# A change to a kernel

A Trainium2 kernel in Tile. Each change is traced through the code before it is run; then its result is given, and at the end why.

## The inputs

From the reference program:

~~~python
kernel_name = 'mk_flamingo_gated_d1_seqx_r4_f1fa02'
~~~

The reference program's inputs, by name, type and shape:

~~~text
x: float32 [4, 512, 512]
ctx_2048: float32 [4, 512, 512]
g_xattn: float32 [1]
g_ffn: float32 [1]
L0_xattn_ln_w: float32 [512]
L0_xattn_ln_b: float32 [512]
L0_xattn_wq: float32 [2048, 512]
L0_xattn_wq_scale: float32 []
L0_xattn_q_in_scale: float32 [512]
L0_xattn_wqx: float32 [2048, 512]
L0_xattn_wqx_scale: float32 []
L0_xattn_qx_in_scale: float32 [512]
L0_xattn_wk: float32 [1024, 512]
L0_xattn_wk_scale: float32 []
L0_xattn_k_in_scale: float32 [512]
L0_xattn_wv: float32 [1024, 512]
L0_xattn_wv_scale: float32 []
L0_xattn_v_in_scale: float32 [512]
L0_xattn_w_kv_x: float32 [2048, 512]
L0_xattn_qln_w: float32 [128]
L0_xattn_qln_b: float32 [128]
L0_xattn_kln_w: float32 [128]
L0_xattn_kln_b: float32 [128]
L0_xattn_qxln_w: float32 [128]
L0_xattn_qxln_b: float32 [128]
L0_xattn_kxln_w: float32 [128]
L0_xattn_kxln_b: float32 [128]
L0_xattn_wproj: float32 [512, 4096]
L0_xattn_proj_w_scale: float32 []
L0_xattn_proj_in_scale: float32 []
L0_xattn_proj_smooth: float32 [4096]
L0_ffn_w_gate_up: float32 [4096, 512]
L0_ffn_w_down: float32 [512, 2048]
~~~

## The kernel

This version passes the check below. Parts that the changes do not touch are left out, as marked.

~~~python
from contextlib import ExitStack
from functools import partial
import concourse.bass as bass
import concourse.tile as tile
from concourse import mybir
from concourse.masks import make_identity
from concourse._compat import with_exitstack
F32 = mybir.dt.float32
F16 = mybir.dt.float16
BF16 = mybir.dt.bfloat16
U16 = mybir.dt.uint16
AF = mybir.ActivationFunctionType
ALU = mybir.AluOpType
AX = mybir.AxisListType
PSUM = bass.MemoryType.PSUM
DRAM = bass.MemoryType.DRAM
B, S, H = 4, 512, 512
G, HPG, D = 8, 2, 128
NIC = H // 128
NT = S // 128
NCH = 2 * G * HPG
F = 2048
EPS = 1e-5
MAGIC = 1.5 * 2.0**23
ROUND7 = 1.5 * 2.0**30
# ... lines 26 to 32 stand in the diff
    "w1": [-100, -100, -100, -100, -100, -100, -100, -99, -99, -99, -99, -99, -95, -95, -87, -86],
    "a1": [-99, -98, -97, -96, -96, -96, -96, -88, -87, -86, -85, -85, -85, -85, -85, -85, -84, -84, -84,
        0, 1, 1, 2, 2, 2, 2, 2, 2, 3, 3, 5, 5, 5, 6, 7, 7, 7, 7, 8, 8],
    "w2": [-4, 0, 1, 2, 3, 6, 11, 11, 11, 15, 16, 16, 16, 17, 18, 20],
    "a2": [7, 7, 10, 13, 14, 14, 14, 15, 16, 17, 18, 20, 24, 26, 30, 30, 31, 31, 31, 33, 33, 34, 37, 41,
        41, 43, 43, 45, 45, 45, 47, 47, 53, 53, 53, 53, 54, 55, 57, 61],
    "a3": [55, 55, 55, 55, 55, 58, 58, 58, 60, 60, 60, 61, 63, 70, 70, 70, 70, 70, 70, 71, 73, 75, 75,
        75, 75, 75, 78, 80, 81, 84, 84, 84, 84, 84, 84, 87, 88, 92, 92, 93],
# ... lines 41 to 51 left out
    "early": {"4": [[0, [0, 16]]], "3": [[0, [16, 32]]], "2": [[1, [0, 32]]], "1": [[2, [0, 16]]], "0":
        [[2, [16, 32]]]},
    "tn": 2,
    "tt": [0, 1, 1, 1, 1, 1, 1, 2, 1, 2, 1, 2, 2, 1, 1, 0],
# ... lines 56 to 59 left out
    "vl": 3,
    "cp": [4, 5, 9, 10],
    "cl": "pppp",
}
class Ordered:
    on = [False]
    def __init__(self, tc, engine):
        self.tc, self.engine = tc, engine
    def __getattr__(self, name):
        f = getattr(self.engine, name)
# ... lines 70 to 89 left out
    wproj: bass.AP,
    wgu: bass.AP,
    wdn: bass.AP,
    out: bass.AP,
):
    nc = tc.nc
    cfg = PLAN
    v, sc, pe = [Ordered(tc, e) for e in (nc.vector, nc.scalar, nc.tensor)]
# ... lines 98 to 109 stand in the diff
    v.memset(mhalf4, -0.5)
    warm = const.tile([128, 1], F32, name="warm")
    sc.activation(warm, mhalf4[:, 0:1], AF.Exp)
    pp_p = ctx.enter_context(tc.tile_pool(name="pp_p", bufs=1, space=PSUM))
    keep = ctx.enter_context(ExitStack())
    xap = keep.enter_context(tc.tile_pool(name="xap", bufs=4))
    ptp = keep.enter_context(tc.tile_pool(name="ptp", bufs=3))
    attn = ctx.enter_context(ExitStack())
    pp_o = keep.enter_context(tc.tile_pool(name="pp_o", bufs=1, space=PSUM))
    zp = attn.enter_context(tc.tile_pool(name="zp", bufs=2))
    wfp = attn.enter_context(tc.tile_pool(name="wfp", bufs=4))
    def load_x(b):
        zs = []
        for tt in range(NT):
            xt = zp.tile([128, H], F32, name="xt", tag="xt", bufs=4)
            sy.dma_start(out=xt, in_=x[b * S + tt * 128 : b * S + tt * 128 + 128])
            zs.append(xt)
        return zs
    icol = const.tile([128, 4, NIC], F32, name="icol")
    sc.dma_start(out=icol, in_=in_cols)
    x_tiles = {0: load_x(0)}
    scl = const.tile([128, 8], F32, name="scl")
    sc.dma_start(out=scl[:, 0:6], in_=scales.broadcast_to((128, 6)))
    lnwb = const.tile([128, 2, NIC], F32, name="lnwb")
    sc.dma_start(out=lnwb, in_=ln_wb)
# ... lines 135 to 138 left out
    wf0 = [load_w(0, 0, ic, sc) for ic in range(NIC)]
    wb = const.tile([128, 2, 2, 384], F32, name="wb")
    sy.dma_start(out=wb, in_=qk_wb.broadcast_to((128, 2, 2, 384)))
    gt = const.tile([128, 2], F32, name="gt")
    sy.dma_start(out=gt, in_=gates.broadcast_to((128, 2)))
    smo = const.tile([128, NCH], F32, name="smo")
    sy.dma_start(out=smo, in_=smooth)
    tg = const.tile([128, 2], F32, name="tg")
    wmax = const.tile([128, 4], F32, name="wmax")
    rwmax = const.tile([128, 4], F32, name="rwmax")
    rs = const.tile([128, 4, NIC], F32, name="rs")
    lnq = const.tile([128, 2, 4, NIC], F32, name="lnq")
    sw = const.tile([128, 2, NIC, 3], F32, name="sw")
    swv = const.tile([128, 2, NIC], F32, name="swv")
    cs = const.tile([128, 4], F32, name="cs")
    rcs = const.tile([128, 4], F32, name="rcs")
    epsv = const.tile([128, 2, 2, 3], F32, name="epsv")
    rsm = const.tile([128, NCH], F32, name="rsm")
    psc = const.tile([128, 1], F32, name="psc")
# ... lines 158 to 160 left out
    def consts_first():
        m4 = const.tile([128, 4], F32, name="m4")
        v.tensor_reduce(m4, icol, AX.X, ALU.max)
        mt = pp_o.tile([128, S], F32, name="mt", tag="po", bufs=1)
        pe.transpose(mt[0:4, 0:128], m4, ident)
        v.reciprocal(rs, icol)
        yield
        mx = const.tile([4, 1], F32, name="mx4")
        v.tensor_reduce(mx, mt[0:4, 0:128], AX.X, ALU.max)
        v.tensor_scalar(rs, rs, 2.0**-8, None, ALU.mult)
        dg = const.tile([4, 4], F32, name="dg")
        v.tensor_scalar(dg, ident[0:4, 0:4], mx, None, ALU.mult)
        pe.matmul(mt[:, 128:132], ones[0:4, :], dg, start=True, stop=True)
        yield
        v.tensor_copy(wmax, mt[:, 128:132])
        yield
        v.reciprocal(rwmax, wmax)
        yield
        for dst, t in (
            (sw[:, 0, :, 0], 0),
            (sw[:, 0, :, 1], 0),
            (sw[:, 0, :, 2], 1),
            (swv[:, 0], 2),
        ):
            v.tensor_scalar(dst, icol[:, t], rwmax[:, t : t + 1], None, ALU.mult)
    def consts_ln():
        for i in range(2):
# ... lines 188 to 194 stand in the diff
        v.reciprocal(rsm, smo)
        v.tensor_scalar(cs, cs, 256.0, None, ALU.mult)
        v.tensor_tensor(psc, scl[:, 4:5], scl[:, 5:6], ALU.mult)
        v.reciprocal(rcs, cs)
        v.tensor_scalar(
            rsm[:, 0:16], rsm[:, 0:16], cs[:, 2:3], 2.0**-8, ALU.mult, ALU.mult
        )
        v.tensor_tensor(rcs, rcs, rcs, ALU.mult)
# ... lines 203 to 208 stand in the diff
    def consts_gates():
        sc.activation(tg, gt, AF.Tanh)
        v.tensor_scalar(psc, psc, tg[:, 0:1], 256.0, ALU.mult, ALU.mult)
    wsum = const.tile([128, 48], F32, name="wsum")
# ... lines 213 to 225 stand in the diff
            yield
            mv = sm.tile([128, NT, 2], F32, name="mv1")
            for tt in range(NT):
                st = sm.tile([128, 6], F32, name="st1")
                v.bn_stats(st, zs[tt])
                if tt:
                    v.bn_aggr(mv[:, tt - 1], st_)
                st_ = st
                yield
            v.bn_aggr(mv[:, NT - 1], st_)
            yield
            t2 = sm.tile([128, 5, NT], F32, name="t21")
            v.tensor_scalar(t2[:, 0], mv[:, :, 1], EPS, None, ALU.add)
            gp.tensor_tensor(t2[:, 1], t2[:, 0], mhalf4, ALU.pow)
            yield
            v.tensor_tensor(t2[:, 2], t2[:, 1], t2[:, 1], ALU.mult)
            yield
            v.tensor_tensor(t2[:, 2], t2[:, 2], mv[:, :, 1], ALU.mult)
            yield
            v.tensor_scalar(t2[:, 2], t2[:, 2], EPS, None, ALU.add)
            gp.tensor_tensor(t2[:, 3], t2[:, 2], mhalf4, ALU.pow)
            yield
            v.tensor_tensor(t2[:, 3], t2[:, 3], t2[:, 1], ALU.mult)
            yield
            v.scalar_tensor_tensor(t2[:, 4], mv[:, :, 0], -1.0, t2[:, 3], ALU.mult, ALU.mult)
            yield
            for tt in range(NT):
                r, m = t2[:, 3, tt : tt + 1], t2[:, 4, tt : tt + 1]
                if tt % 2 if b == 0 else tt in cfg["nv"]:
                    v.tensor_scalar(zs[tt], zs[tt], r, m, ALU.mult, ALU.add)
                else:
                    sc.activation(zs[tt], zs[tt], AF.Identity, scale=r, bias=m)
                if b:
                    yield
            if b == 0:
                yield
            pss, ybs, yhs = {}, {}, {}
            def turn_x(ic):
                if b == 0 and ic > 1:
                    ps = pp_s.tile([128, 2, S], F32, name="ps_s")[:, 0]
                else:
                    ps = pp_o.tile(
                        [128, S], F32, name="ps_t", tag="po" if b == 0 and ic else "rb", bufs=1
                    )
                for tt in range(NT):
                    pe.transpose(
                        ps[:, tt * 128 : tt * 128 + 128],
                        zs[tt][:, ic * 128 : ic * 128 + 128],
                        ident,
                    )
                pss[ic] = ps
            def scale(ic, ts=range(4)):
# ... lines 278 to 284 stand in the diff
                    w, o = lnq[:, 0, t, ic : ic + 1], lnq[:, 1, t, ic : ic + 1]
                    if ic == 1 if b == 0 else (ic * 4 + t + 16 * (b - 1)) in cfg["dv"]:
                        v.tensor_scalar(yb[:, t], pss[ic], w, o, ALU.mult, ALU.add)
                    else:
                        sc.activation(yb[:, t], pss[ic], AF.Identity, scale=w, bias=o)
                ybs[ic] = yb
            def clip(ic):
                v.tensor_scalar(ybs[ic], ybs[ic], -FP8_TOP, FP8_TOP, ALU.max, ALU.min)
            def nudge(ic):
                yh = yhs[ic] = ybs[ic].bitcast(F16)
                v.tensor_scalar(yh, ybs[ic], NUDGE, None, ALU.mult)
            def fp8(ic):
                yh = yhs[ic]
                yx = zp.tile([128, S], F16, name="yx", tag="yx", bufs=2)
                v.tensor_scalar(
                    t_[:, ic].bitcast(U16), yh[:, 0:3].bitcast(U16), ROUND7, ROUND7, ALU.add, ALU.subtract
                )
                v.tensor_scalar(
                    yx.bitcast(U16), yh[:, 3].bitcast(U16), ROUND7, ROUND7, ALU.add, ALU.subtract
                )
                sy.dma_start(out=qx_d[b][:, ic], in_=yx)
            todo = [(turn_x, ic) for ic in range(NIC)] if b == 0 else [(turn_x, 0)]
            none = lambda ic: None
            for ic in range(NIC + 1 if b else 0):
                early, late = [partial(scale, ts=ts) if ic < NIC else none for ts in ((0, 1), (2, 3))]
                turn = turn_x if ic + 1 < NIC else none
                todo += [(early, ic), (clip, ic - 1), (late, ic), (nudge, ic - 1), (turn, ic + 1), (fp8, ic - 1)]
# ... lines 312 to 318 left out
            for f, ic in todo:
                f(ic)
                yield
        def prep_cross():
            def load(b):
                t_ = xa[1, b] = xap.tile([128, NIC, 3, S], F16, name="xa")
                sy.dma_start(out=t_[:, :, 0], in_=qx_d[b])
                cf = []
                for ic in range(NIC):
                    c = zp.tile([128, S], F32, name="cf", tag="xt", bufs=4)
                    sy.dma_start(out=c, in_=ctxT[b, ic * 128 : ic * 128 + 128])
                    cf.append(c)
                return t_, cf
            for b in range(B):
                t_, cf = load(b)
                yield
                for ic in range(NIC):
                    sc.copy(t_[:, ic, 1], cf[ic])
                    (gp if cfg["cl"][ic] == "p" else v).tensor_tensor(t_[:, ic, 2], cf[ic], t_[:, ic, 1], ALU.subtract)
                    yield
        def prep_w(ty, g, wf, mul="v", low="v"):
            wq = wts[ty, g] = wqp.tile([128, NIC, 2, 512], F16, name="wq")
            ms = sm.tile([128, NIC, 3], F32, name="ms", bufs=2)
            def mean(ic):
                if mul == "s":
                    for s in range(3):
                        jk = zp.tile([128, 128], F32, name="jk", tag="jk", bufs=2)
                        sc.activation(
                            jk, wf[ic][:, s * 128 : s * 128 + 128], AF.Copy, accum_out=ms[:, ic, s : s + 1]
                        )
                    return
                v.tensor_reduce(
                    ms[:, ic],
                    wf[ic][:, 0:384].rearrange("p (s d) -> p s d", d=128),
                    AX.X,
                    ALU.add,
                    negate=True,
                )
            def shift(ic):
                v.scalar_tensor_tensor(
                    ms[:, ic], ms[:, ic], (-1.0 if mul == "s" else 1.0) / 128, sw[:, ty, ic], ALU.mult, ALU.mult
                )
            def scale(ic):
                w = wf[ic][:, 384:512]
                sc.activation(w, w, AF.Copy, scale=swv[:, ty, ic : ic + 1])
                for s in range(3):
                    w = wf[ic][:, s * 128 : s * 128 + 128]
                    a, m = sw[:, ty, ic, s : s + 1], ms[:, ic, s : s + 1]
                    if mul == "s":
                        sc.activation(w, w, AF.Identity, scale=a, bias=m)
                    else:
                        v.tensor_scalar(w, w, a, m, ALU.mult, ALU.add)
            def split(ic):
                sc.copy(wq[:, ic, 0], wf[ic])
                (gp if low == "p" else v).tensor_tensor(
                    wq[:, ic, 1], wf[ic], wq[:, ic, 0], ALU.subtract
                )
            steps = [(f, ic) for ic in range(NIC) for f in (mean, shift, scale, split)]
            if mul == "s":
                steps = [(f, ic) for f in (mean, shift) for ic in range(NIC)]
                steps += [(f, ic) for ic in range(NIC) for f in (scale, split)]
            for f, ic in steps:
                f(ic)
                yield
        class Block:
# ... lines 384 to 398 stand in the diff
                                tk = slice((pr * 2 + i) * 128, (pr * 2 + i + 1) * 128)
                                for t, h in terms:
                                    pe.matmul(
                                        self.ps[:, i, a:z],
                                        xt[:, ic, t, tk],
                                        wq[:, ic, h, a:z],
                                        start=(ic == 0 and (t, h) == terms[0]),
                                        stop=(ic == NIC - 1 and (t, h) == terms[-1]),
                                    )
            def proj_sq(self, i):
                for s in range(3):
                    jk = zp.tile([128, 128], F32, name="jk", tag="jk", bufs=2)
                    sc.activation(
                        jk,
                        self.ps[:, i, s * 128 : s * 128 + 128],
                        AF.Square,
                        accum_out=self.ss[:, 0, i, s : s + 1],
                    )
            def proj_var(self):
                ss = self.ss
                v.scalar_tensor_tensor(
                    ss[:, 1], ss[:, 0], 1.0 / 128, epsv[:, self.ty], ALU.mult, ALU.add
# ... lines 421 to 427 stand in the diff
                v.tensor_tensor(
# ... lines 429 to 435 stand in the diff
                for i in range(2):
                    for s in range(3):
                        yield
                        zz = z[:, i, s * 128 : s * 128 + 128]
                        v.scalar_tensor_tensor(
                            zz,
                            zz,
                            ss[:, 2, i, s : s + 1],
                            wb[:, 1, ty, s * 128 : s * 128 + 128],
                            ALU.mult,
                            ALU.add,
                        )
            def proj_split(self, z, low=None):
                hl = self.hl = zp.tile([128, 2, 2, 384], F16, name="hl", tag="hl", bufs=2)
                sc.copy(hl[:, :, 0], z)
                (low or gp).tensor_tensor(hl[:, :, 1], z, hl[:, :, 0], ALU.subtract)
            def proj_turn(self, pr):
                hl = self.hl
                sy.dma_start_transpose(
                    self.qk[:, pr * 2 : pr * 2 + 2].rearrange("p t c q -> p (t c) q"),
                    hl.rearrange("p i a b -> p (i a b)"),
                )
# ... lines 458 to 544 stand in the diff
            got = []
            def load():
                if todo:
                    got.append(load_w(*todo.pop(0), sc))
            load()
            yield
            load()
            yield
            for ty, g in groups:
                n = 0
                for _ in prep_w(ty, g, got, "v", cfg["l3"][g] if ty == 0 else "v"):
# ... lines 556 to 558 left out
                    if n % 4 in (3, 0):
                        yield
                del got[:NIC]
        def abs_sums():
            wt = None
            for i in range(49):
                if wt is not None:
                    sc.activation(wt, wt, AF.Abs, accum_out=wsum[:, i - 1 : i])
                if i < 48:
                    src = (wgu if i < 32 else wdn).rearrange("p a b -> p (a b)")
                    wt = zp.tile([128, 512], F32, name="wt", tag="xt", bufs=4)
                    sc.dma_start(out=wt, in_=src[:, i % 32 * 512 : i % 32 * 512 + 512])
                yield
        def run(gen):
            if gen is not None:
                for _ in gen:
                    pass
        order = [(0, int(cfg["ord"][i]), int(cfg["ord"][i + 1])) for i in range(0, len(cfg["ord"]), 2)]
        order += [(ty, g, b) for ty in range(2) for g in range(G - 2 * ty) for b in range(B) if (ty, g, b) not in order]
        order += [(1, g, b) for b in range(B) for g in range(G - 2, G)]
        blocks = {}
        def pair_block(k):
            m = k // 2
            if m not in blocks:
                blocks[m] = Block(*order[m])
            return blocks[m]
        n_steps = 2 * len(order)
        groups = [(ty, g) for ty in range(2) for g in range(G)]
        n_self = 2 * G * B
        def go(gen, n=1):
            for _ in range(n):
                next(gen, None)
        plan = {}
        def put(gen, point, n=1):
            plan.setdefault(point, []).append((gen, n))
        def background(point):
            for gen, n in plan.pop(point, ()):
                go(gen, n)
        units = {}
        prev, turn = [], []
        def together(a, b):
            a, b = iter(a), iter(b)
            live = True
# ... lines 602 to 660 stand in the diff
        go(a, 2)
        go(c)
        go(a)
        go(c)
        go(a)
        go(c)
        go(a)
        go(c, 2)
        go(a, 2)
        consts_ln()
        go(w)
        go(a)
        go(w)
        go(a)
        go(w)
        go(a)
        go(w, 2)
        go(a)
        go(w)
        go(a, 2)
        go(w)
        go(a, 4)
        go(w)
        go(a)
        run(w)
        go(a, 2)
        w1, w2 = [
            prep_w(0, g, [load_w(0, g, ic, sy) for ic in range(NIC)], cfg[f"m{g}"], cfg[f"l{g}"])
            for g in (1, 2)
        ]
        a1, a2, a3 = [prep_self(b) for b in range(1, B)]
        sc.activation(wb[:, :, :, 0:256], wb[:, :, :, 0:256], AF.Copy, scale=D**-0.5)
        blk, ps, ss, z = pair_block(0), {}, {}, {}
        def part(name, i=None):
# ... lines 695 to 706 stand in the diff
                blk.proj_sq(1)
            elif name == "H":
                blk.proj_vh(i)
            elif name == "V":
                blk.proj_var()
            elif name == "O":
                z[i] = blk.proj_out(i)
            elif name == "N":
                run(blk.proj_norm(z[i]))
            elif name == "S":
                blk.proj_split(z[i], v)
                blk.proj_turn(i)
        streams = dict(a=a, w1=w1, a1=a1, w2=w2, a2=a2, a3=a3)
        for k_, gen in streams.items():
            for point in cfg[k_]:
                put(gen, point)
        background(-100)
        for i, act in enumerate(cfg["anch"]):
            part(act[0], int(act[1]) if act[1:] else None)
            background(i - 99)
        blk.ps = blk.ss = None
        w, c = weights(groups[3:]), prep_cross()
        for point in cfg["w3"]:
            put(w, point)
        for s in range(20, n_steps):
            put(w, 5 * s + 3)
        for s in range(n_steps - 46, n_steps - 22, 4):
            put(w, 5 * s + 1)
        for b in range(B):
            s = 5 * (n_self - 10 + 3 * b)
            put(c, s - 1)
            for i in cfg["cp"]:
                put(c, s + i)
        w = abs_sums()
        for s in range(n_self + 4, n_steps):
            put(w, 5 * s + 3)
        consts_gates()
        wp = [None] * 3
        cats, early = {}, {}
        def load_cat(i):
            if i in (0, 1):
                pool, tag = wqp, "wq"
# ... lines 749 to 755 stand in the diff
                    ps, cats[t][:, c], wp[c // 12][:, c % 12], start=(c == 0), stop=(c == NCH - 1)
# ... lines 757 to 762 stand in the diff
            to_go = n_steps - s
            if to_go in (16, 12, 8):
                i = 4 - to_go // 4
                wp[i] = xap.tile([128, 12, H], F16, name="wp", tag="xa")
                n = min(12, NCH - 12 * i)
                gp.dma_start(out=wp[i][:, 0:n], in_=wproj[:, 12 * i : 12 * i + n])
            if to_go == 9:
                load_cat(0)
            if to_go == 6:
                load_cat(1)
            if to_go == 4:
                load_cat(2)
                ps = pp_p.tile([128, 2, 512], F32, name="ps_p", tag="pp")
                early.update({0: ps[:, 0], 1: ps[:, 1]})
            if to_go == 3:
                early[2] = pp_o.tile([128, 512], F32, name="ps_t", tag="rb", bufs=1)
            for i, chunks in cfg["early"].get(str(to_go), ()):
# ... lines 780 to 795 stand in the diff
        ffp = ph.enter_context(tc.tile_pool(name="ffp", bufs=1, side="right"))
        x1p = ph.enter_context(tc.tile_pool(name="x1p", bufs=2, side="right"))
        sm = ph.enter_context(tc.tile_pool(name="sm2", bufs=4, side="right"))
        stg = ph.enter_context(ExitStack())
        wtp = stg.enter_context(tc.tile_pool(name="wtp", bufs=cfg["wb"], side="right"))
        pj = ph.enter_context(tc.tile_pool(name="pj", bufs=2, space=PSUM, side="right"))
        pa = ph.enter_context(tc.tile_pool(name="pa", bufs=2, space=PSUM, side="right"))
        gu = ffp.tile([128, NIC, 2 * F], BF16, name="gu")
        dn = ffp.tile([128, F // 128, H], BF16, name="dn")
        ws_ = const.tile([128, 2], F32, name="ws_")
        th = const.tile([128, 2], F32, name="th")
        def scales_of_weights():
            tot = sm.tile([128, 2], F32, name="tot")
            v.tensor_reduce(tot[:, 0:1], wsum[:, 0:32], AX.X, ALU.add)
            v.tensor_reduce(tot[:, 1:2], wsum[:, 32:48], AX.X, ALU.add)
            pt_ = pj.tile([128, 2], F32, name="ptot", tag="pj")
            pe.matmul(pt_, ones, tot, start=True, stop=True)
            v.tensor_scalar(ws_[:, 0:1], pt_[:, 0:1], 1.0 / (2 * F * H), EPS, ALU.mult, ALU.max)
            v.tensor_scalar(ws_[:, 1:2], pt_[:, 1:2], 1.0 / (F * H), EPS, ALU.mult, ALU.max)
            v.reciprocal(th, ws_)
        loads = []
        def load_wt():
            i = len(loads)
            if i < 24:
# ... lines 820 to 823 left out
                sy.dma_start(out=wt, in_=src)
                loads.append(wt)
        def ternary(i):
# ... lines 827 to 830 left out
            sc.activation(wt, wt, AF.Copy, scale=th[:, k : k + 1], bias=MAGIC)
            yield
            v.tensor_scalar(wt, wt, MAGIC - 1, MAGIC + 1, ALU.max, ALU.min)
            if i % cfg["tn"] == 0:
                v.tensor_scalar(dst, wt, MAGIC, None, ALU.subtract)
            else:
                sc.activation(dst, wt, AF.Copy, bias=-MAGIC)
            yield
        x1s, nts, scs = {}, {}, {}
        def proj2(t):
            xt = x1p.tile([128, H], F32, name="xt2", bufs=3)
            sy.dma_start(out=xt, in_=x[t * 128 : t * 128 + 128])
            if t in early:
                ps = early[t]
            else:
                ps = pj.tile([128, H], F32, name="psj", tag="pj")
                proj2_mm(ps, t)
            x1 = x1p.tile([128, H], F32, name="x1", bufs=B * NT)
            v.scalar_tensor_tensor(x1, ps, psc, xt, ALU.mult, ALU.add)
            st = sm.tile([128, 6], F32, name="st2")
            v.bn_stats(st, x1)
            mv = sm.tile([128, 2], F32, name="mv2")
            v.bn_aggr(mv, st)
            t2 = sm.tile([128, 4], F32, name="t22")
            v.tensor_scalar(t2[:, 0:1], mv[:, 1:2], EPS, None, ALU.add)
# ... lines 856 to 883 left out
        tiles, terns = [], []
# ... lines 885 to 908 left out
        def gate_up(t):
            h = hp.tile([128, F], F32, name="h")
            s2 = scs[t]
            mx = sm.tile([128, 8], F32, name="mx")
# ... lines 913 to 941 left out
        def down(t, ht):
            ps = pj.tile([128, H], F32, name="psd", tag="pj")
# ... lines 944 to 996 left out
def kernel(**inputs):
# ... lines 998 to 1004 left out
    for i, a in enumerate(_layout(inputs)):
        a = _np.ascontiguousarray(a)
        arrays[f"in_{i}_dram"] = a
        args.append(nc.dram_tensor(f"in_{i}_dram", a.shape, _mybir.dt.from_np(a.dtype), kind="ExternalInput").ap())
    for i, (shape, dtype) in enumerate(_OUTS):
        dt = _mybir.dt.from_np(_np.dtype(dtype))
        args.append(nc.dram_tensor(f"out_{i}_dram", shape, dt, kind="ExternalOutput").ap())
# ... lines 1012 to 1016 left out
~~~

## The check

Each version is built for the chip and then run in the instruction-level simulator with its race detector on. The run must end, and the outputs must be finite and agree with the reference within bounds. A version can fail by a data race, a semaphore race, a deadlock, NaN or inf, wrong values, a read of memory that it has not written, or a refusal by the build. The simulator fills memory that was never written with NaN and refuses most reads of bytes that still belong to an earlier tile. Tile gives a tile its slot at its first write; tiles of one tag take their slots in the order in which the code first writes them, while other ready work may be reordered; a deadlock over slots is found when the kernel is built.

## Change 1, to the kernel above

~~~diff
--- before.py
+++ after.py
@@ -26,7 +26,8 @@
 FP8_TOP = 448.0 / 256.0
 NUDGE = 1.0 + 2.0**-14
 KVX_SCALE = 2.0**8
-LN_P_SCALE = 15 * 0.6931471805599453
+SHIFT_UP = 1.0 + 2.0**-10
+LN_P_SCALE = 14 * 0.6931471805599453
 PLAN = {
     "a": [-100, -100, -100, -100, -100, -100, -100, -100, -100, -100, -100, -100, -100, -100, -100, -100,
         -100, -100, -100, -100, -100, -100, -100, -100],
@@ -98,12 +99,19 @@
     gp, sy = nc.gpsimd, nc.sync
     const = ctx.enter_context(tc.tile_pool(name="const", bufs=1))
     dram = ctx.enter_context(tc.tile_pool(name="dram", bufs=1, space=DRAM))
-    cat_d = [dram.tile([NT, 128, NCH, 128], F16, name=f"cat_d{b}") for b in range(B)]
+    cat_d = [dram.tile([S, NCH, 128], F16, name=f"cat_d{b}") for b in range(B)]
+    rsm_d = dram.tile([NCH, 128], F32, name="rsm_d")
     qx_d = [dram.tile([128, NIC, S], F16, name=f"qx_d{b}") for b in range(B)]
     ident = const.tile([128, 128], F32, name="ident")
     make_identity(nc, ident)
     ones = const.tile([128, 128], F32, name="ones")
     v.memset(ones, 1.0)
+    ident16 = const.tile([128, 128], F16, name="ident16")
+    v.tensor_copy(ident16, ident)
+    ones16 = const.tile([128, 128], F16, name="ones16")
+    v.memset(ones16, 1.0)
+    lnp = const.tile([128, 1], F32, name="lnp")
+    v.memset(lnp, LN_P_SCALE)
     mhalf = const.tile([128, 2, 3], F32, name="mhalf")
     v.memset(mhalf, -0.5)
     mhalf4 = const.tile([128, NT], F32, name="mhalf4")
@@ -188,7 +196,7 @@
             v.tensor_tensor(
                 lnq[:, i], rs, lnwb[:, i : i + 1].broadcast_to((128, 4, NIC)), ALU.mult
             )
-    def consts_rest():
+    def consts_rest(load_rsr):
         for dst, t in ((sw[:, 1, :, 0], 3), (sw[:, 1, :, 1], 3)):
             v.tensor_scalar(dst, icol[:, t], rwmax[:, t : t + 1], None, ALU.mult)
         v.tensor_tensor(cs, wmax, scl[:, 0:4], ALU.mult)
@@ -203,6 +211,13 @@
         v.tensor_scalar(
             rsm[:, 16:32], rsm[:, 16:32], 2.0**-8 / KVX_SCALE, None, ALU.mult
         )
+        rt = pp_o.tile([128, S], F32, name="rt", tag="po", bufs=1)
+        pe.transpose(rt[0:NCH, 0:128], rsm, ident)
+        rr = const.tile([NCH, 128], F32, name="rr")
+        v.tensor_copy(rr, rt[0:NCH, 0:128])
+        sy.dma_start(out=rsm_d, in_=rr)
+        for i in range(2):
+            load_rsr(i)
         for ty, s, t in ((0, 0, 0), (0, 1, 0), (0, 2, 1), (1, 0, 3), (1, 1, 3)):
             for i in range(2):
                 v.tensor_scalar(epsv[:, ty, i, s : s + 1], rcs[:, t : t + 1], EPS, None, ALU.mult)
@@ -213,13 +228,24 @@
     with attn as ph:
         wqp = ph.enter_context(tc.tile_pool(name="wqp", bufs=4))
         qkp = ph.enter_context(tc.tile_pool(name="qkp", bufs=3))
-        vp = ph.enter_context(tc.tile_pool(name="vp", bufs=4))
+        n_blocks = [0]
+        vp = ph.enter_context(tc.tile_pool(name="vp", bufs=1))
+        v_tiles = [vp.tile([128, NT, 260], F16, name=f"vv{i}") for i in range(4)]
+        for t in v_tiles:
+            gp.memset(t[:, :, 256:258], 1.0)
         ep = ph.enter_context(tc.tile_pool(name="ep", bufs=4))
         cp = ph.enter_context(tc.tile_pool(name="cp", bufs=2))
         sm = ph.enter_context(tc.tile_pool(name="sm", bufs=4))
         pp_s = ph.enter_context(tc.tile_pool(name="pp_s", bufs=2, space=PSUM))
         xa = {}
         wts = {}
+        rsr = {}
+        def load_rsr(i):
+            rsr[i] = cp.tile([128, 8, 128], F32, name="rsr", bufs=2)
+            sy.dma_start(
+                out=rsr[i].rearrange("p c d -> p (c d)"),
+                in_=rsm_d[8 * i : 8 * i + 8].rearrange("c (o d) -> o (c d)", o=1).broadcast_to((128, 1024)),
+            )
         def prep_self(b):
             t_ = xa[0, b] = xap.tile([128, NIC, 3, S], F16, name="xa")
             zs = x_tiles.pop(b, None) or load_x(b)
@@ -278,7 +304,7 @@
                 if ts[0]:
                     yb = ybs[ic]
                 elif b == 0 and ic == 2:
-                    yb = ep.tile([128, 4, S], BF16, name="yb", tag="p16", bufs=2)
+                    yb = ep.tile([128, 4, S], BF16, name="yb", tag="e", bufs=2)
                 else:
                     yb = zp.tile([128, 4, S], BF16, name="yb", tag="yb", bufs=2)
                 for t in ts:
@@ -384,15 +410,16 @@
             def __init__(self, ty, g, b):
                 self.ty, self.g, self.b = ty, g, b
                 self.qk = qkp.tile([128, NT, 6, 128], F16, name="qk")
-                self.v = vp.tile([128, NT, 2, 128], F16, name="vv")
-            def proj_mm(self, pr, together):
+                self.v = v_tiles[n_blocks[0] % 4]
+                n_blocks[0] += 1
+            def proj_mm(self, pr, groups):
                 xt, wq = xa[self.ty, self.b], wts[self.ty, self.g]
                 if self.ty == 0:
                     parts = [(0, 256, 0), (256, 384, 1), (384, 512, 2)]
                     parts = [(a, z, ((t, 0), (t, 1))) for a, z, t in parts]
                 else:
                     parts = [(0, 256, ((0, 0), (0, 1))), (256, 512, ((1, 0), (1, 1), (2, 0)))]
-                for tiles in ((0, 1),) if together else ((0,), (1,)):
+                for tiles in groups:
                     for a, z, terms in parts:
                         for ic in range(NIC):
                             for i in tiles:
@@ -421,7 +448,7 @@
                 )
                 gp.tensor_tensor(ss[:, 2], ss[:, 1], mhalf, ALU.pow)
             def proj_vh(self, pr):
-                sc.copy(self.v[:, pr * 2 : pr * 2 + 2, 0], self.ps[:, :, 384:512])
+                sc.copy(self.v[:, pr * 2 : pr * 2 + 2, 128:256], self.ps[:, :, 384:512])
             def proj_out(self, pr):
                 ty, ps = self.ty, self.ps
                 z = zp.tile([128, 2, 384], F32, name="z", tag="z", bufs=3)
@@ -429,7 +456,7 @@
                     z, ps[:, :, 0:384], wb[:, 0, ty : ty + 1].broadcast_to((128, 2, 384)), ALU.mult
                 )
                 vt = self.v[:, pr * 2 : pr * 2 + 2]
-                v.tensor_tensor(vt[:, :, 1], ps[:, :, 384:512], vt[:, :, 0], ALU.subtract)
+                v.tensor_tensor(vt[:, :, 0:128], ps[:, :, 384:512], vt[:, :, 128:256], ALU.subtract)
                 return z
             def proj_norm(self, z):
                 ty, ss = self.ty, self.ss
@@ -458,87 +485,99 @@
         class Unit:
             def __init__(self, blk, j):
                 self.blk, self.j = blk, j
-                self.ps, self.es = [], []
-                self.pt = ptp.tile([128, NT, 2 * NT, 128], F16, name="pt")
-                self.nm = sm.tile([128, 3, NT], F32, name="nm", bufs=6)
-            def scores(self, pr):
-                qk, j, nm = self.blk.qk, self.j, self.nm
-                ps = pp_s.tile([128, 2, S], F32, name="ps_s")
+                self.pt = ptp.tile([128, 2, 2, NT, 256], F16, name="pt")
+                self.ob = cp.tile([128, NT, 128], BF16, name="ob")
+                self.ps, self.dg, self.po, self.e = {}, {}, {}, {}
+            def scores(self, h):
+                qk, j = self.blk.qk, self.j
+                ps = self.ps[h] = pp_s.tile([128, NT, 256], F32, name="ps_s")
+                for t in range(NT):
+                    for n, (kc, qc) in enumerate(((2, j), (2, j + 3), (5, j))):
+                        pe.matmul(
+                            ps[:, t],
+                            qk[:, t, kc],
+                            qk[:, 2 * h : 2 * h + 2, qc],
+                            start=(t % 2 == 0 and n == 0),
+                            stop=False,
+                            skip_group_check=True,
+                        )
+            def top(self, h):
+                self.mx = sm.tile([128, 256], F32, name="mx", bufs=2)
+                v.tensor_reduce(self.mx, self.ps[h].rearrange("p t q -> p q t"), AX.X, ALU.max)
+            def top_turn(self):
+                self.mt = pp_o.tile([128, 2, 128], F32, name="mt", tag="rb", bufs=1)
                 for i in range(2):
-                    t = pr * 2 + i
-                    pe.matmul(ps[:, i], qk[:, t, j], qk[:, :, 2], start=True, stop=False)
-                    pe.matmul(ps[:, i], qk[:, t, j], qk[:, :, 5], start=False, stop=False)
-                    pe.matmul(ps[:, i], qk[:, t, j + 3], qk[:, :, 2], start=False, stop=True)
-                n2 = nm[:, 0, pr * 2 : pr * 2 + 2]
-                v.tensor_reduce(n2, ps, AX.X, ALU.max, negate=True)
-                self.ps.append(ps)
-            def shift(self, pr):
-                n2 = self.nm[:, 0, pr * 2 : pr * 2 + 2]
-                v.tensor_scalar(n2, n2, LN_P_SCALE, None, ALU.add)
-            def exps(self, pr):
-                nm, ps = self.nm, self.ps[pr]
+                    pe.transpose(self.mt[:, i], self.mx[:, i * 128 : i * 128 + 128], ident)
+            def shift(self, h):
+                nm = sm.tile([128, 2, 2], F32, name="nm", bufs=4)
+                v.tensor_reduce(nm[:, 0], self.mt, AX.X, ALU.max, negate=True)
+                v.scalar_tensor_tensor(nm[:, 1], nm[:, 0], SHIFT_UP, nm[:, 0], ALU.mult, ALU.min)
+                dg = self.dg[h] = sm.tile([128, 2, 128], F16, name="dg", bufs=2)
                 for i in range(2):
-                    qt = pr * 2 + i
-                    e = ep.tile([128, S], F32, name="e")
-                    sc.activation(
-                        e, ps[:, i], AF.Exp, bias=nm[:, 0, qt : qt + 1], accum_out=nm[:, 1, qt : qt + 1]
+                    v.tensor_scalar(dg[:, i], ident16, nm[:, 1, i : i + 1], None, ALU.mult)
+            def shift_mm(self, h):
+                ps, dg = self.ps[h], self.dg.pop(h)
+                for i in range(2):
+                    pe.matmul(
+                        ps[:, 2 * i : 2 * i + 2],
+                        ones16,
+                        dg.rearrange("p (o i) q -> p o (i q)", o=1).broadcast_to((128, 2, 256)),
+                        start=False,
+                        stop=True,
+                        skip_group_check=True,
                     )
-                    self.es.append(e)
-            def split(self, pr, low):
-                p16 = ep.tile([128, 2, 2, S], F16, name="p16", bufs=2)
+            def exps(self, h):
+                e = self.e[h] = ep.tile([128, NT, 256], F32, name="e", bufs=2)
+                sc.activation(e, self.ps.pop(h), AF.Exp, bias=lnp)
+                sc.copy(self.pt[:, h, 0], e)
+            def low(self, h, engine):
+                e = self.e.pop(h)
                 for i in range(2):
-                    e = self.es[pr * 2 + i]
-                    sc.copy(p16[:, i, 0], e)
-                    low.tensor_tensor(p16[:, i, 1], e, p16[:, i, 0], ALU.subtract)
-                sy.dma_start_transpose(
-                    self.pt[:, pr * 2 : pr * 2 + 2].rearrange("p t c q -> p (t c) q"),
-                    p16.rearrange("p i a b -> p (i a b)"),
-                )
-            def recip(self):
-                v.reciprocal(self.nm[:, 2], self.nm[:, 1])
-            def recip_store(self):
-                self.rd = dram.tile([1, S], F32, name="rd", bufs=4)
-                sc.dma_start(out=self.rd.rearrange("o (t p) -> p (o t)", p=128), in_=self.nm[:, 2])
-            def recip_row(self):
-                self.rbs = cp.tile([128, S], F32, name="rbs", bufs=2)
-                sc.dma_start(out=self.rbs, in_=self.rd.broadcast_to((128, S)))
-            def pv(self):
-                blk, pt, nm = self.blk, self.pt, self.nm
-                po = pp_o.tile([128, S], F32, name="po", bufs=1)
-                n = 0
-                for tt in range(NT):
-                    for vh, phl in ((0, 0), (0, 1), (1, 0)):
-                        pe.matmul(
-                            po,
-                            blk.v[:, tt, vh],
-                            pt[:, :, phl * NT + tt],
-                            start=(n == 0),
-                            stop=(n == 3 * NT - 1),
-                        )
-                        n += 1
-                self.po = po
-            def evac(self):
-                blk = self.blk
+                    t = slice(2 * i, 2 * i + 2)
+                    engine.tensor_tensor(self.pt[:, h, 1, t], e[:, t], self.pt[:, h, 0, t], ALU.subtract)
+            def pv(self, h):
+                vv, pt = self.blk.v, self.pt
+                po = self.po[h] = pp_o.tile([128, 2, 132], F32, name="po", tag="po", bufs=1)
+                for i in range(2):
+                    q = slice(i * 128, i * 128 + 128)
+                    for t in range(NT):
+                        for n, (pl, a, z) in enumerate(((0, 128, 257), (0, 0, 128), (1, 128, 257))):
+                            pe.matmul(
+                                po[:, i, 0 : z - a],
+                                pt[:, h, pl, t, q],
+                                vv[:, t, a:z],
+                                start=(t == 0 and n == 0),
+                                stop=(t == NT - 1 and n == 2),
+                                skip_group_check=True,
+                            )
+            def evac(self, h):
+                blk, po = self.blk, self.po.pop(h)
                 c = blk.ty * 16 + blk.g * 2 + self.j
-                ob = cp.tile([128, S], BF16, name="ob")
-                v.scalar_tensor_tensor(ob, self.po, rsm[:, c : c + 1], self.rbs, ALU.mult, ALU.mult)
+                r = sm.tile([128, 2], F32, name="r", bufs=4)
+                v.reciprocal(r, po[:, :, 128])
                 yield
+                for i in range(2):
+                    v.scalar_tensor_tensor(
+                        self.ob[:, 2 * h + i], po[:, i, 0:128], r[:, i : i + 1], rsr[c // 8][:, c % 8], ALU.mult, ALU.mult
+                    )
+                    yield
+            def quant(self):
+                ob = self.ob
                 v.tensor_scalar(ob, ob, -FP8_TOP, FP8_TOP, ALU.max, ALU.min)
                 yield
-                oh = cp.tile([128, S], F16, name="oh")
+                oh = self.oh = cp.tile([128, NT, 128], F16, name="oh")
                 v.tensor_scalar(oh, ob, NUDGE, None, ALU.mult)
                 yield
-                oq = oh
                 v.tensor_scalar(
                     oh.bitcast(U16), oh.bitcast(U16), ROUND7, ROUND7, ALU.add, ALU.subtract
                 )
-                self.oq = oq
+                yield
             def store(self):
                 blk = self.blk
                 c = blk.ty * 16 + blk.g * 2 + self.j
                 sc.dma_start(
-                    out=cat_d[blk.b][:, :, c].rearrange("t p q -> p t q"),
-                    in_=self.oq.rearrange("p (t q) -> p t q", q=128),
+                    out=cat_d[blk.b][:, c].rearrange("(t p) d -> p t d", p=128),
+                    in_=self.oh,
                 )
         def weights(groups):
             todo = [(ty, g, ic) for ty, g in groups for ic in range(NIC)]
@@ -602,59 +641,70 @@
             while live:
                 live = next(a, 0) is None
                 live = (next(b, 0) is None) or live
-        def proj(k):
+        def proj(k, groups=((0,), (1,))):
             blk = pair_block(k)
-            if k == 1:
-                blk.ps = pp_s.tile([128, 2, 512], F32, name="ps_s")
-            else:
-                blk.ps = pp_p.tile([128, 2, 512], F32, name="ps_p", tag="pp")
-            blk.ss = sm.tile([128, 3, 2, 3], F32, name="ss")
-            blk.proj_mm(k % 2, k == 0)
+            if 0 in groups[0]:
+                if k == 1:
+                    blk.ps = pp_s.tile([128, 2, 512], F32, name="ps_s")
+                else:
+                    blk.ps = pp_p.tile([128, 2, 512], F32, name="ps_p", tag="pp")
+                blk.ss = sm.tile([128, 3, 2, 3], F32, name="ss")
+            blk.proj_mm(k % 2, groups)
             return blk, k % 2
+        halves = []
         def step(s, k):
             u = units[s] = Unit(blocks[s // 2], s % 2) if s >= 0 else None
             p = prev.pop() if prev else None
+            norm = iter(())
             if turn:
                 turn.pop()()
-            if p:
-                p[0].proj_sq(0)
-                p[0].proj_sq(1)
-                p[0].proj_vh(p[1])
-            if s >= 2:
-                units[s - 2].recip_row()
-            if s >= 3:
-                units.pop(s - 3).store()
-            if s >= 1:
-                units[s - 1].recip()
-            background(5 * s)
-            if u:
-                u.scores(0)
-            if p:
-                p[0].proj_var()
-            if u:
-                u.shift(0)
-                u.exps(0)
-                u.split(0, v if s >= n_steps - cfg['vl'] else gp)
-            if p:
-                z = p[0].proj_out(p[1])
-            background(5 * s + 1)
-            if s >= 1:
-                units[s - 1].recip_store()
-            if u:
-                u.scores(1)
-                u.shift(1)
-                u.exps(1)
-                u.split(1, v if s >= n_steps - cfg['vl'] else gp)
-            if s >= 2:
-                units[s - 2].pv()
-            background(5 * s + 2)
-            together(p[0].proj_norm(z) if p else (), units[s - 2].evac() if s >= 2 else ())
-            background(5 * s + 3)
-            if 0 <= k < n_steps:
-                prev.append(proj(k))
+            for h in range(2):
+                n = 2 * s + h
+                before = units[(n - 1) // 2] if n >= 1 else None
+                two = units[(n - 2) // 2] if n >= 2 else None
+                if before:
+                    before.exps((n - 1) % 2)
+                    before.low((n - 1) % 2, v if s >= n_steps - cfg["vl"] else gp)
+                if h == 0:
+                    if p:
+                        p[0].proj_sq(1)
+                        p[0].proj_vh(p[1])
+                elif 0 <= k < n_steps:
+                    pair_block(k).proj_sq(0)
+                background(5 * s + 2 * h)
+                if u:
+                    u.scores(h)
+                if h == 0 and p:
+                    z = p[0].proj_out(p[1])
+                    p[0].proj_var()
+                    norm = p[0].proj_norm(z)
+                if u:
+                    u.top(h)
+                if two:
+                    two.pv(n % 2)
+                if u:
+                    u.top_turn()
+                if h == 0:
+                    background(5 * s + 1)
+                go(norm, 3)
+                if u:
+                    u.shift(h)
+                if 0 <= k < n_steps:
+                    proj(k, ((h,),))
+                if u:
+                    u.shift_mm(h)
+                if h:
+                    background(5 * s + 3)
+                together(norm if h else iter([]), two.evac(n % 2) if two else ())
+                if h and two:
+                    run(two.quant())
+                    two.store()
+                    units.pop((n - 2) // 2)
             if p:
                 p[0].proj_split(z)
                 turn.append(partial(p[0].proj_turn, p[1]))
+            if 0 <= k < n_steps:
+                prev.append((pair_block(k), k % 2))
             background(5 * s + 4)
         Ordered.on[0] = True
         a, w, c = prep_self(0), prep_w(0, 0, wf0, "v", "p"), consts_first()
@@ -695,12 +745,13 @@
             if name == "P":
                 if i == 2:
                     prev.append(proj(2))
+                    prev[0][0].proj_sq(0)
                 else:
-                    proj(i)
+                    proj(i, ((0, 1),) if i == 0 else ((0,), (1,)))
                     ps[i], ss[i] = blk.ps, blk.ss
                 return
             if name == "R":
-                return consts_rest()
+                return consts_rest(load_rsr)
             blk.ps, blk.ss = ps[i], ss[i]
             if name == "Q":
                 blk.proj_sq(0)
@@ -749,7 +800,9 @@
             else:
                 pool, tag = (ptp, "pt") if (i - 2) % 4 else (xap, "xa")
             cats[i] = pool.tile([128, NCH, 128], F16, name="cat", tag=tag)
-            sy.dma_start(out=cats[i], in_=cat_d[i // NT][i % NT])
+            sy.dma_start_transpose(
+                cats[i], cat_d[i // NT][i % NT * 128 : i % NT * 128 + 128].rearrange("t c d -> t (c d)")
+            )
         def proj2_mm(ps, t, chunks=range(NCH)):
             for c in chunks:
                 pe.matmul(
@@ -757,6 +810,8 @@
                 )
         for s in range(n_steps):
             Ordered.on[0] = cfg["p0"] <= s < n_steps - 3
+            if s in (36, 68):
+                load_rsr(s // 32 + 1)
             if s == 3:
                 step(-1, 6)
             step(s, s + 3 if s < 3 else s + 4)
@@ -780,16 +835,16 @@
                 proj2_mm(early[i], i, range(*chunks))
         for point in sorted(plan):
             background(point)
-        units[n_steps - 1].recip()
-        units[n_steps - 2].recip_row()
-        units[n_steps - 1].recip_store()
-        units[n_steps - 1].recip_row()
-        units[n_steps - 3].store()
-        for s in (n_steps - 2, n_steps - 1):
-            units[s].pv()
-            run(units[s].evac())
-            units[s].store()
-            for i, chunks in cfg["early"].get(str(n_steps - 2 - s), ()):
+        last = units[n_steps - 1]
+        last.exps(1)
+        last.low(1, v)
+        for h in range(2):
+            last.pv(h)
+            run(last.evac(h))
+        run(last.quant())
+        last.store()
+        for to_go in (0, -1):
+            for i, chunks in cfg["early"].get(str(to_go), ()):
                 proj2_mm(early[i], i, range(*chunks))
         Ordered.on[0] = False
     with ExitStack() as ph:
~~~

### Trace

1. Diff in order.
 - Constants: `SHIFT_UP` is new and `LN_P_SCALE` uses 14.
 - `cat_d` is now [S, NCH, 128]; `rsm_d`, `ident16`, `ones16` and `lnp` are added.
 - `consts_rest` transposes `rsm` into `rt` (PSUM tag "po"), stores it, and loads `rsr`.
 - `vp` holds four fixed V tiles, with `gp.memset` on columns 256:258.
 - `yb` of b 0, ic 2 uses tag "e".
 - `proj_mm` takes groups; `proj_vh` and `proj_out` use new V columns.
 - `Unit` is rewritten: keys on partitions, a max through `mt` (tag "rb", bufs=1), the shift added by matmul, and the row sum from the ones column.
 - `step` is reordered, `cats` load by DMA transpose, and the tail is rewritten.

2. Scores. `ps_s` is [128, 4, 256] fp32, 4 KiB, two banks; tiles t=0,1 share the first and t=2,3 the second. `start=(t % 2 == 0 and n == 0)` clears the first bank at t=0. At t=1, n=0 there is no start, the bits of those columns are clear, and the write overwrites; n=1,2 add. t=2 and t=3 repeat this in the second bank. The Trainium skill's PSUM page gives exactly this idiom: `first_mm` only on the first matmul in a bank, with disjoint columns. `shift_mm` writes `ps[:, 2*i:2*i+2]`, 512 columns in one bank, without start, so it adds. Sound.

3. Does the shift land on the right query? `mx` is [keys in a tile, 256 queries]; its two transposes give `mt[q, i, key]`; the max over X gives nm[q, i]. `dg[:, i]` is diagonal, and `ones16.T @ dg` spreads nm[q, i] over all key rows. The fp16 rounding is per query, and the same shifted exponent feeds numerator and sum, so it cancels. Exponents peak near 16384, inside fp16.

4. PV. `po` is [128, 2, 132] fp32, 1056 bytes, one bank. For i=0 the start clears, twelve matmuls follow, and column 128 gathers hi and lo times one. For i=1 the start clears bits only, and group 0 is complete with its data kept. `vv[:, t, 128:257]` reads column 256, written by `gp.memset(t[:, :, 256:258], 1.0)`. Columns 0:256 come from `proj_vh` and `proj_out`. Initialised.

5. `rsr` has bufs=2. `load_rsr(2)` at s=36 takes the slot of `rsr[0]`; groups 0 to 3 of ty 0 fill 32 units, and a unit is evacuated one step later, so the last use is near step 32 unless the hidden `ord` pulls group 4 or later ahead. `load_rsr(3)` at 68 replaces `rsr[1]`, last used near 64. No clash in the printed order.

6. Tag "e": `yb` of 4 x 512 bf16 is 4096 bytes, and `e` of 4 x 256 fp32 is 4096 bytes. Removing `p16` frees two 4 KiB slots, and `rbs` to `rsr` adds 4 KiB. Growth is small.

7. Tag "rb", bufs=1. Before the change its printed users were the `ps_t` of `turn_x` and `early[2]`. Now every `top_turn` writes `mt` there, twice a step. Can a `ps_t` be alive across a `top_turn`? The stream points settle this. For b≥1 the calls run: 1 load, 4 bn_stats, 1 last aggregate, 6 for t2, 4 normalisations, making 16; then todo. Dropping empty entries gives turn0, early0, late0, turn1, early1, clip0, late1, nudge0, turn2, fp8_0, early2, clip1, late2, nudge1, turn3 and so on, 24 items. The total of 40 equals the length of each of `a1`, `a2` and `a3`, so the mapping fits although the filtering lines are left out.

8. First trip, `a1`: call 20 is turn1 at point 0, call 21 early1 at point 1, call 23 late1 at point 2. In step 0:
 - `background(0)` writes `ps_t`;
 - `u.top_turn()` for h=0 needs the same slot, which is freed only after late1;
 - late1 is issued at `background(5 * s + 2 * h)` with h=1.

 Before that come `u.shift(0)` on Vector (reads `mt`), `shift_mm`, and `before.exps(0)` on Scalar. So mt waits for late1, and in program order late1 stands behind shift on Vector or behind exps on Scalar. That is a cycle if each engine keeps code order.

9. Is code order kept? `Ordered.on[0] = cfg["p0"] <= s < n_steps - 3` decides. `p0` and the body of `Ordered` are left out. With ordering off, late1 has its inputs ready and may run ahead, freeing the slot. So step 8 alone depends on `p0`, and later trips need checking.

10. `a2`: calls 17 to 19 are turn0, early0, late0 at point 31 = 5*6+1, between `top_turn` and `shift` of step 6. There `ps_t` waits for `mt`, whose reader `shift` comes later on Vector. A Vector share of early0 or late0 would stand in front of it; `dv` is left out. Call 20 is turn1 at 33, and late1 is call 23 at 37 = 5*7+2. Step 7, h=0 runs `top_turn` and `shift` in between, and `exps(0)` precedes `background(37)`. The same cycle, on either engine.

11. `a3`: call 20, turn1, at 71 = 5*14+1; early1 at 73; late1 at 75. In step 14, h=1 `top_turn` and `shift(1)` precede `background(73)`. `shift(1)` waits for `mt`, which waits for early1 and late1. A Vector share stands behind `shift(1)`; a Scalar late1 at `background(75)` stands behind `exps(1)`, issued at the top of step 15. turn2 at 75, early2 at 78, late2 at 81 span steps 15 and 16 likewise. Only a `p0` beyond about 16 of 128 steps would leave all these unordered.

12. `early[2]` also has tag "rb". Its first write is at to_go 1, after the last step's `top_turn`, so the slot is free after the last `shift`.

13. Tail: `exps(1)`, `low(1, v)`, then `pv(h)` and `evac(h)` alternate on the single "po" slot; `exps(0)` ran in the final step. `quant` and `store` precede the final early chunks. `cat` by transpose gives [d, c, token], as `proj2_mm` wants: fp16, 128 rows.

14. Weighing. Numbers, banks and initialisation hold. The single "rb" slot is held by `ps_t` over one or more `top_turn` calls while its releasing reads are issued behind consumers of `mt`. With per-engine ordering on in any of steps 0 to 16, the forecast is a slot deadlock found at the build. The doubt lies in the unprinted `p0` and `Ordered` body.

Verdict before the run: it deadlocks (chance of passing: 36 in 100).

### Result

The version read memory that it had not written, or went out of bounds.

~~~text
RuntimeError: Attempt to read data for sbuf tensor xa_433 (id: 89) accessed memory that's uninitialized
~~~

## Trying a fix

The message names `xa_433`, an activation tile, read by a projection before it was written; no step found this. `proj(k)` used to follow `background(5 * s + 3)`. The change's `proj(k, ((h,),))` issues the first half at h=0, after points 5s and 5s+1 only, yet it reads all four `ic` chunks. `a1` has 40 calls; late3 to the last `fp8` stand at 7 and 8. Step 1 projects k=4, block 2, likely the first of b=1, so it reads `t_[:, 3]` before `fp8(3)` writes it. `a3` ends at 92 and 93, in step 18, with the same slip likely for b=3; `weights` advances at 5s+3 too. A repair must put each operand's writes before the first half. Moving these points to 5s+1 keeps the split projection; `a2` already ends at 61 = 5*12+1.

~~~diff
--- before.py
+++ after.py
@@ -34,10 +34,10 @@
     "w1": [-100, -100, -100, -100, -100, -100, -100, -99, -99, -99, -99, -99, -95, -95, -87, -86],
     "a1": [-99, -98, -97, -96, -96, -96, -96, -88, -87, -86, -85, -85, -85, -85, -85, -85, -84, -84, -84,
-        0, 1, 1, 2, 2, 2, 2, 2, 2, 3, 3, 5, 5, 5, 6, 7, 7, 7, 7, 8, 8],
+        0, 1, 1, 2, 2, 2, 2, 2, 2, 3, 3, 5, 5, 5, 6, 6, 6, 6, 6, 6, 6],
     "w2": [-4, 0, 1, 2, 3, 6, 11, 11, 11, 15, 16, 16, 16, 17, 18, 20],
     "a2": [7, 7, 10, 13, 14, 14, 14, 15, 16, 17, 18, 20, 24, 26, 30, 30, 31, 31, 31, 33, 33, 34, 37, 41,
         41, 43, 43, 45, 45, 45, 47, 47, 53, 53, 53, 53, 54, 55, 57, 61],
     "a3": [55, 55, 55, 55, 55, 58, 58, 58, 60, 60, 60, 61, 63, 70, 70, 70, 70, 70, 70, 71, 73, 75, 75,
-        75, 75, 75, 78, 80, 81, 84, 84, 84, 84, 84, 84, 87, 88, 92, 92, 93],
+        75, 75, 75, 78, 80, 81, 84, 84, 84, 84, 84, 84, 87, 88, 91, 91, 91],
     "w3": [21, 22, 23, 23, 23, 25, 26, 31, 33, 43],
     "anch": ["P0", "Q0", "P1", "H0", "R", "V0", "H1", "O0", "Q1", "N0", "V1", "S0", "O1", "N1", "S1", "P2"],
@@ -781,5 +781,5 @@
             put(w, point)
         for s in range(20, n_steps):
-            put(w, 5 * s + 3)
+            put(w, 5 * s + 1)
         for s in range(n_steps - 46, n_steps - 22, 4):
             put(w, 5 * s + 1)
~~~

The lists keep 40 calls each, and all chunks are now written before the first half in steps 1 and 18. Late3 of `a1` moves ahead of `shift(0)`, which releases tag "rb" earlier in code order. Weight calls keep their number per step. Risks are the unprinted `w3` and `ord`, which could hide another operand written too late, and a slot cycle from the earlier weight calls. The failed run had got past the build, so a pass is more likely than not. Chance of passing: 66 in 100.

The patched version read memory that it had not written, or went out of bounds.

~~~text
RuntimeError: Attempt to read data for sbuf tensor wq_1831 (id: 263) accessed memory that's uninitialized
~~~

### A second try, on top of the first

The first fault is gone; the patch fell short on the weights. The message now names `wq_1831`, a split weight tile, which `proj_mm` reads as `wq[:, ic, h, a:z]` before `split(ic)` wrote all of it. The first try moved the weight calls of steps 20 onward to 5s+1, but the loop over `cfg["w3"]` feeds the same generator and was left as it stood. Its list is not printed; likely an entry at 5s+2 or 5s+3 completes a group that the same step projects. By elimination: `w2` ends at 20, point 0 of step 4, before that step's halves, and the calls for steps 82 to 102 stand at 5s+1. Again the change's `proj(k, ((h,),))` at h=0 sets it off. A repair has to bring every such call to 5s+1; mapping the points in the loop does so for any list without negative points.

~~~diff
--- before.py
+++ after.py
@@ -779,5 +779,5 @@
         w, c = weights(groups[3:]), prep_cross()
         for point in cfg["w3"]:
-            put(w, point)
+            put(w, point if point < 0 else point - max(point % 5 - 1, 0))
         for s in range(20, n_steps):
             put(w, 5 * s + 1)
~~~

Points 5s and 5s+1 stay, and 5s+2 to 5s+4 become 5s+1, so a weight call that preceded the old projection of its step now precedes the new first half. The number of calls and their order within the generator stay. The risks are a slot cycle, since a split may now stand before a read of the tile it replaces, several calls meeting at one point, and a later fault that both reads hid, in values or in a slot. Chance of passing: 66 in 100.

The patched version passed the check.

The run confirms the second cause, that weight calls came too late; the patched version was not run on a chip. The two patched versions differ only in the loop over `cfg["w3"]`, so the late call is one that this loop placed. "Its list is not printed" is false: the first try's diff shows `"w3": [21, 22, 23, 23, 23, 25, 26, 31, 33, 43]`. Its points 22, 23, 33 and 43 have residue 2 or 3. If `n` grows by one per step of `prep_w` (those lines are left out), the tenth call writes the last split of group 3, at 43 = 5*8+3. Whether step 8 projects that group rests on `ord`, which is not printed. "A repair has to bring every such call to 5s+1" is too strict: only the calls that a step's first half needs must come before it, and 5s would serve as well. The patch cures the fault and keeps the split projection, but it moves every `w3` call of residue 2 or 3, needed in its step or not. The mapping would move a 5s+4 point too, but the list has none. The `a3` and `range(20, n_steps)` hunks were never tested alone.

## Why change 1 failed

The rule that decides both reads, from the code and from Tile's access-history dependencies: a read is ordered only behind writes traced before it. A producer whose call is traced later is no producer for that read, so Tile has nothing to wait for.

In the passing kernel, `background(5 * s + 3)` stood before `prev.append(proj(k))`, so a point of residue 3 still served that step's projection. That order protected the activations and the weights alike.

A chip would be harmed: TensorE would multiply whatever bytes the slot held.

The trace in hindsight. No step checked the moved projection. Step 1 wrote only "`step` is reordered", and step 4 closed initialisation for `vv` alone. Step 7 had counted 40 calls, and `a1` ends in 8, 8. Setting `5 * s + 3` beside `proj(k, ((h,),))` would have exposed the late producer, given that `order[2]` uses b=1, which rests on the unprinted `ord`. The same look at `put(w, point)` would have raised the question for the weights.

Steps 8 to 11 built a slot cycle on tag "rb", and step 14 forecast it. The result refutes it: a slot deadlock appears at the build, whereas this version built and reached the simulator. The assumption was that per-engine code order was on for those steps, though step 9 had left that open.

The patched version still has such a span: in `a2`, turn1 at 33 and late1 at 37 are unmoved, with the first `top_turn` of step 7 between them. It passes, so the span alone is no fault. Step 14's claim that initialisation holds was also false.

To carry over. When a consumer moves earlier within a step that also issues scheduled background producers, map each producer's last scheduled point to its new place in the step, and check that it is still traced before the first read.
